# A change to a kernel

A Trainium2 kernel in raw Bass. Each change is traced through the code before it is run; then its result is given, and at the end why.

## The inputs

From the reference program:

~~~python
kernel_name = 'mk_adaln_ffn_d1_seqx_r8_3a8685'
~~~

The reference program's inputs, by name, type and shape:

~~~text
x: float32 [32, 32, 512]
itok_B_0_23: int32 [32]
L0_cond_W: float32 [512, 512]
L0_cond_b: float32 [512]
L0_cond_lora_As: float32 [32, 512, 16]
L0_cond_lora_Bs: float32 [32, 16, 512]
L0_ffn_router_w: float32 [512, 16]
L0_ffn_router_b: float32 [16]
L0_ffn_router_bias: float32 [16]
L0_ffn_ew1: float32 [16, 512, 128]
L0_ffn_eb1: float32 [16, 128]
L0_ffn_ew2: float32 [16, 512, 128]
L0_ffn_eb2: float32 [16, 128]
L0_ffn_ew3: float32 [16, 128, 512]
L0_ffn_eb3: float32 [16, 512]
L0_ffn_sw1: float32 [512, 256]
L0_ffn_sb1: float32 [256]
L0_ffn_sw2: float32 [512, 256]
L0_ffn_sb2: float32 [256]
L0_ffn_sw3: float32 [256, 512]
L0_ffn_sb3: float32 [512]
~~~

## The kernel

This version passes the check below. Parts that the changes do not touch are left out, as marked.

~~~python
from contextlib import ExitStack
import concourse.bass as bass
from concourse import mybir
F32 = mybir.dt.float32
F32R = mybir.dt.float32r
I32 = mybir.dt.int32
U32 = mybir.dt.uint32
BF16 = mybir.dt.bfloat16
ALU = mybir.AluOpType
ACT = mybir.ActivationFunctionType
AX = mybir.AxisListType
P = 128
SEQS, SEQ_LEN, DIM = 32, 32, 512
T = SEQS * SEQ_LEN
TILES = T // P
KC = DIM // P
SLOTS, RANK = 32, 16
LORA_SCALE = 32 / RANK
SEQ_PER_GROUP = P // RANK
COLS, QUARTER = 32, P // 32
GROUPS_L = SEQS * RANK // P
GT = T // GROUPS_L
E, INTER, SHARED = 16, 128, 256
GROUPS, PER_GROUP, LIM, K = 4, 4, 2, 2
PAIRS = 4
TOP = 8
BLOCKS = (K * T + E * (P - 1)) // P
FULL = K * T // P
BPAD = 32
W12 = KC * 2 * INTER
IC = SHARED // P
HALF = T // 2
XCHUNKS = GROUPS_L + 1
WARM_UP = 10
LOW_ON_PE = (5, 6, 7)
STACK = 96
# ... lines 37 to 45 left out
LOOP_AT, LEFT_AT, LOW_AT = range(BPAD, BPAD + 3)
STORED_AT = BPAD + 4
LOW_STORED_AT = STORED_AT + TILES // 2 * Y_RING
LOW_BLOCKS = (K * T - T) // P
UPPER_W12 = E // 2 * W12
STAGES = TILES // 2 + 1
assert E // 2 == TILES == 2 * GROUPS_L
assert K <= LIM and 2 * PAIRS == TILES and P == 1 << 7
assert LOOP_END == 28 and DRAINED == UNROLL - 1 == 3 and FULL % UNROLL == 0
def program(nc, x, xT, seq_slot, condWT, cond_b, lora, router_w, router_b, router_bias,
            w12, b12, w3, b3s, sw12, sb12, sw3, out):
    xt_rows = nc.dram_tensor("xt_rows", (T, DIM), F32, kind="Internal").ap()
    y_rows = nc.dram_tensor("y_rows", (K * T + BLOCKS * P, DIM), F32, kind="Internal").ap()
    with ExitStack() as ctx:
        def sb(name, shape, dt=F32):
            return ctx.enter_context(nc.sbuf_tensor(name, shape, dt))
        def sem(name):
            return ctx.enter_context(nc.semaphore(name))
        bank = [ctx.enter_context(nc.psum_tensor(f"bank{i}", [P, 512], F32)) for i in range(8)]
# ... lines 65 to 81 left out
        gate = nc.alloc_sbuf_tensor_at("gate", [P, TILES, STACK], F32, offset=lh_at)
        arena_at = nc.sbuf_base
        sb("arena", [P, ARENA_KIB * 256])
        def at(kib, name, shape, dt=F32):
            return nc.alloc_sbuf_tensor_at(name, shape, dt, offset=arena_at + kib * 1024)
        xT_split = [(at(32 + 8 * g, f"xT_h{g}", [P, 2, KC, P], F32R), at(36 + 8 * g, f"xT_l{g}", [P, 2, KC, P], F32R))
                    for g in range(GROUPS_L)]
        w12_sb = at(0, "w12_sb", [P, E * W12])
        low_sb = at(0, "low_sb", [P, UPPER_W12 + 2 * TILES * DIM])
        diag = at(104, "diag", [P, len(LOW_ON_PE), P])
        condW_split = at(64, "condW_h", [P, KC, DIM], F32R), at(72, "condW_l", [P, KC, DIM], F32R)
        xT_raw = at(80, "xT_raw01", [P, 2, 2, KC, P])
        xT_raw2 = at(164, "xT_raw2", [P, 2, KC, P])
        condW_raw = at(88, "condW_raw", [P, KC, DIM])
        sw12_raw = at(88, "sw12_raw", [P, 2, KC, SHARED])
        w3_sb = at(64, "w3_sb", [P, E * DIM])
        xtT_split = [(at(96, "xtT_h0", [P, KC, HALF], F32R), at(104, "xtT_l0", [P, KC, HALF], F32R)),
                     (at(112, "xtT_h1", [P, KC, HALF], F32R), at(120, "xtT_l1", [P, KC, HALF], F32R))]
        w12_now = at(96, "w12_now", [P, 2, W12])
        x_sb = at(112, "x_sb", [P, TILES, DIM])
        sw12_split = at(128, "sw12_h", [P, 2, KC, SHARED], F32R), at(136, "sw12_l", [P, 2, KC, SHARED], F32R)
        xgT_sb = at(128, "xgT_sb", [P, 2, KC, P])
        y_ring = at(132, "y_ring01", [P, 2, DIM]), at(176, "y_ring23", [P, 2, DIM])
        glT_sb = at(138, "glT_sb", [P, 2, P])
        hT_sb = at(140, "hT_sb", [P, 2, P])
        sw3_raw = at(144, "sw3_raw", [P, IC, DIM])
        sw3_split = at(148, "sw3_h", [P, IC, DIM], F32R), at(144, "sw3_l", [P, IC, DIM], F32R)
        xt_ring = at(148, "xt_ring01", [P, 2, DIM]), at(176, "xt_ring23", [P, 2, DIM])
        lora_raw = at(152, "lora_raw", [P, 2, 2 * DIM])
        loraA_sb = at(160, "loraA_sb", [P, KC, P])
# ... lines 112 to 122 stand in the diff
        ident = sb("ident", [P, P])
        ones = sb("ones", [P, P])
        upper_b = sb("upper_b", [P, P], BF16)
        ones_b = sb("ones_b", [P, P], BF16)
        lmask = sb("lmask", [P, SEQ_PER_GROUP, SEQ_LEN])
        tri16 = sb("tri16", [P, E, E])
        cols_i = sb("cols_i", [P, P], I32)
        cols = sb("cols", [P, BPAD])
        part_i = sb("part_i", [P, 1], I32)
        part16_i = sb("part16_i", [P, 1], I32)
        part16 = sb("part16", [P, 1])
        slot_no_i = sb("slot_no_i", [P, BPAD], I32)
        both = sb("both", [P, E])
        slot_i = sb("slot_i", [P, GROUPS_L], I32)
        slot_f = sb("slot_f", [P, GROUPS_L])
        slot_f2 = sb("slot_f2", [P, GROUPS_L])
        lora_row = sb("lora_row", [P, GROUPS_L], I32)
# ... lines 140 to 142 left out
        sc = sb("sc", [P, TILES, E])
# ... lines 144 to 146 left out
        pick = sb("pick", [P, TILES, K], U32)
        val = sb("val", [P, K, TILES])
# ... lines 149 to 151 left out
        sel = sb("sel", [P, K, TILES, E])
        chosen = sb("chosen", [P, TILES, E], BF16)
        gateT = sb("gateT", [STACK, T], F32R)
# ... lines 155 to 160 left out
        eid_f = sb("eid_f", [1, BPAD])
# ... lines 162 to 169 left out
        need_i = sb("need_i", [1, STAGES], I32)
        eid = sb("eid", [1, BPAD + 4 + STAGES * Y_RING], I32)
        low_base = sb("low_base", [1, E])
        upper_empty = sb("upper_empty", [1, 1])
        rows_stored = [sem(f"rows_stored{n}") for n in range(TILES // 2)]
        rank = lgs
        pos_i = sb("pos_i", [P, K * TILES], I32)
        off_i = sb("off_i", [P, K * TILES], I32)
# ... lines 178 to 184 stand in the diff
        slot_no = sb("slot_no", [P, BPAD])
        seq_in, small_in, x_in, sw3_in = (
            sem("seq_in"), sem("small_in"), sem("x_in"), sem("sw3_in"))
        condW_in = [sem(f"condW_in{k}") for k in range(KC)]
        xT_in = [sem(f"xT_in{c}") for c in range(XCHUNKS)]
        sw12_in, experts_in = sem("sw12_in"), sem("experts_in")
        lora_in = [sem(f"lora_in{g}") for g in range(GROUPS_L)]
        condW_hi, condW_done, rw_hi, rw_done = sem("condW_hi"), sem("condW_done"), sem("rw_hi"), sem("rw_done")
# ... lines 193 to 203 left out
        logits_done, shifted, exp_done, dve_step = sem("logits_done"), sem("shifted"), sem("exp_done"), sem("dve_step")
# ... lines 205 to 207 left out
        b3s_in, b3s_hi, b3s_done, gate_ones = sem("b3s_in"), sem("b3s_hi"), sem("b3s_done"), sem("gate_ones")
        ahead_read, low_known, low_stored = sem("ahead_read"), sem("low_known"), sem("low_stored")
        left_ready, blk_hit_ready, blk_tok_ready, slot_row_ready = (
            sem("left_ready"), sem("blk_hit_ready"), sem("blk_tok_ready"), sem("slot_row_ready"))
        slot_tok_ready, eid_ready, gate_ready, gateT_done, gateT_copied = (
            sem("slot_tok_ready"), sem("eid_ready"), sem("gate_ready"), sem("gateT_done"), sem("gateT_copied"))
# ... lines 214 to 225 left out
        high_in = [sem(f"high_in{n}") for n in range(TILES // 2)]
# ... lines 227 to 233 left out
        def stored(eng, at, least):
            return [eng.value_load(eid[0:1, at + s:at + s + 1], min_val=16 * least // Y_RING,
                                   max_val=16 * -(-BLOCKS // Y_RING)) for s in range(Y_RING)]
        def cond_bank(i):
            return bank[(0, 1, 7)[i % 3]]
        def hidden_bank(u, m):
            return bank[((7, 0), (2, 3), (1, 5), (7, 6))[u][m]]
        def gate_bank(s):
            return bank[2 + s % 2]
        def up_bank(s):
            return bank[(7, 4)[s % 2]]
        def shared_bank(i):
            return bank[(7, 0, 1, 2, 3, 4, 5, 6)[i]]
        def low_tiles(first, i, n=1):
            return low_sb[:, bass.ds(first + i * DIM, n * DIM)]
# ... lines 249 to 254 left out
        def each_group(eng, first, top, group):
            with eng.Fori(first, FULL, UNROLL) as b:
# ... lines 257 to 265 left out
        def load_experts(eng, first, last, w_sb, w):
            n, width = min(EXPERTS_PER_LOAD, last - first), w.shape[-1]
            for e in range(first, last, n):
# ... lines 269 to 274 left out
        def _(sp):
# ... lines 276 to 295 left out
            sp.wait_ge(condW_done, KC)
# ... lines 297 to 310 left out
            first = low_at(sp)
            low_counts = stored(sp, LOW_STORED_AT, LOW_BLOCKS)
            counts = [stored(sp, STORED_AT + n * Y_RING, LOW_BLOCKS) for n in range(TILES // 2)]
            for i in range(TILES):
                sp.wait_ge(y_copied, UNROLL + i)
                sp.dma_start(x_sb[:, i, :], x[i * P:(i + 1) * P, :]).then_inc(x_in, 16)
            by_tile = y_rows[0:K * T, :].rearrange("(k i p) d -> k p i d", k=K, p=P)
# ... lines 318 to 321 left out
            for n in range(TILES // 2):
                sp.dma_start(low_tiles(first, 2 * n, 2).rearrange("p (i d) -> p i d", i=2), by_tile[0][:, 2 * n:2 * n + 2]
                             ).then_inc(low_in, 16)
            for n in range(TILES // 2):
# ... lines 326 to 329 left out
                sp.dma_start(low_tiles(first, TILES + 2 * n, 2).rearrange("p (i d) -> p i d", i=2),
                             by_tile[1][:, 2 * n:2 * n + 2]).then_inc(high_in[n], 16)
            for n in range(TILES):
                sp.wait_ge(acc_done, n + 1)
                sp.dma_start(out[n * P:(n + 1) * P, :], x_sb[:, n, :]).then_inc(out_stored, 16)
            sp.wait_ge(out_stored, 16 * TILES)
        @block.gpsimd
        def _(pool):
            pool.iota(part_i[:], pattern=[[0, 1]], base=0, channel_multiplier=1).then_inc(consts_ready, 1)
            pool.iota(cols_i[:], pattern=[[1, P]], base=0, channel_multiplier=0).then_inc(consts_ready, 1)
            pool.iota(slot_no_i[:], pattern=[[P, BPAD]], base=0, channel_multiplier=1).then_inc(consts_ready, 1)
# ... lines 341 to 356 left out
            pool.tensor_tensor(lmask[:, 0:QUARTER], lmask[:, 0:QUARTER], lmask[:, QUARTER:], ALU.add).then_inc(consts_ready, 1)
            def gather_lora(g):
                if g >= 2:
                    pool.wait_ge(loraA_turned, g - 1)
                    pool.wait_ge(loraB_done, g - 1)
                pool.indirect_dma_start(lora_raw[:, g % 2, :], None, lora,
                                        bass.IndirectOffsetOnAxis(ap=lora_row[:, g:g + 1], axis=0)).then_inc(lora_in[g], 16)
# ... lines 364 to 369 stand in the diff
                               pattern=[[1, P]], channel_multiplier=-1).then_inc(consts_ready, 1)
            pool.tensor_copy(ones_b[:], ones[:]).then_inc(consts_ready, 1)
            pool.affine_select(out=tri16[:], in_=tri16[:], compare_op=ALU.is_gt, fill=0.0, base=0,
                               pattern=[[1, E], [-1, E]], channel_multiplier=0).then_inc(consts_ready, 1)
            gather_lora(2)
            gather_lora(3)
            pool.wait_ge(logits_done, PAIRS)
            pool.memset(gate[:], 0.0).then_inc(pool_step, 1)
# ... lines 378 to 387 stand in the diff
            def gather(b):
                if b >= 4:
                    pool.wait_ge(xg_turned, b - 3)
                pool.indirect_dma_start(xg_sb[:, b % 4, :], None, xt_rows,
                                        bass.IndirectOffsetOnAxis(ap=slot_tok[:, b:b + 1], axis=0)
                                        ).then_inc(gathered[b % 4], 16)
            def scatter(b):
# ... lines 395 to 397 left out
            def group(g):
                for b in range(g * UNROLL, (g + 1) * UNROLL):
                    if b + AHEAD < BPAD:
# ... lines 401 to 420 left out
        def _(act):
# ... lines 422 to 428 left out
            def hi_lora(g):
# ... lines 430 to 432 left out
                act.copy(loraA_sb[:], bank[5][:].rearrange("p (k r) -> p k r", k=KC)).then_inc(loraA_copied, 1)
# ... lines 434 to 436 left out
            def hi_lhT(g):
                act.wait_ge(lh_masked, g + 1)
                if g >= 1:
                    act.wait_ge(cond_done, 2 * g)
                act.copy(lhT_split[0][:, 0:P], lhT_sb[:, 0:P]).then_inc(lhT_hi, 1)
            def hi_xtT(i):
# ... lines 443 to 447 left out
                act.copy(xtT_whole[i % 2][:], bank[2 + i % 2][:].rearrange("p (k t) -> p k t", k=KC)).then_inc(xt_whole, 1)
# ... lines 449 to 454 left out
            def copy_lgT(q):
                act.wait_ge(lgT_done, q + 1)
                act.activation(lgT[:], bank[6][:, 0:2 * P], ACT.Identity, bias=rb_col[:, 0:1]).then_inc(lgT_copied, 1)
# ... lines 458 to 466 left out
            hi_condW(3)
            hi_xT(2)
            hi_lora(0)
            hi_lhT(0)
            for i in range(TILES):
                g = i // 2 + 1
                if i in (2, 4, 6):
                    copy_lgT((i - 2) // 2)
                if i % 2 == 0 and g < GROUPS_L:
                    hi_lora(g)
                if i in (3, 5, 7):
                    exps((i - 3) // 2)
                if i % 2 == 1 and g < GROUPS_L:
                    hi_lhT(g)
                hi_xtT(i)
                if i % 2 == 0 and g + 2 < XCHUNKS:
                    hi_xT(g + 2)
                if i == 1:
                    load_experts(act, 0, E // 2, w12_sb, w12)
                if i in (3, 4):
                    if i == 3:
                        act.wait_ge(sw12_in, 16)
                    act.copy(sw12_split[0][:, i - 3], sw12_raw[:, i - 3]).then_inc(sw12_hi, 1)
            copy_lgT(PAIRS - 1)
            exps(PAIRS - 1)
            for s in range(2, XT_RING):
                act.wait_ge(xt_stored[s], 16 * TILES // XT_RING)
            def gate_silu(u):
                act.wait_ge(sh_gate_done, u + 1)
                if u >= 2:
                    act.wait_ge(sh_hidden, u - 1)
                act.activation(sg_sb[:, u % 2, :], hidden_bank(u, 0)[:], ACT.Silu,
                               bias=sb12_sb[:, 0, u % IC:u % IC + 1]).then_inc(sh_silu, 1)
            def hi_hs(u):
# ... lines 501 to 508 stand in the diff
            for s in range(2):
# ... lines 510 to 519 stand in the diff
            def expert_of(b):
                return act.value_load(eid[0:1, bass.ds(b, 1)], min_val=0, max_val=E - 1)
            def take_w12(b, s, e):
                if not (isinstance(b, int) and b < 2):
                    act.wait_ge(up_half, b - 1)
                act.copy(w12_now[:, s % 2, :], w12_sb[:, bass.ds(e * W12, W12)]).then_inc(w12_ready, 1)
            def take_b12(b, s, e):
                if not (isinstance(b, int) and b < 2):
                    act.wait_ge(h_ready, b - 1)
                act.copy(b12_now[:, s % 2, :], b12_sb[:, bass.ds(2 * e, 2)]).then_inc(b12_ready, 1)
# ... lines 530 to 532 left out
                act.activation(glT_sb[:, s % 2, :], gate_bank(s)[:, 0:P], ACT.Silu, bias=b12_now[:, s % 2, 0:1]
                               ).then_inc(act_ready, 1)
            def steps(b, s):
                e = expert_of(b + 2)
                copy_xgT(b + 2, s + 2)
                take_w12(b + 2, s + 2, e)
                silu(b + 1, s + 1)
                take_b12(b + 2, s + 2, e)
# ... lines 541 to 550 stand in the diff
            for n in range(2):
# ... lines 552 to 557 stand in the diff
            def group(b):
                for s in range(UNROLL):
                    steps(b + s, s)
            def drain(n):
                for s in range(n):
                    if s + 2 < n:
                        e = expert_of(top + (UNROLL + s + 2))
                        copy_xgT(top + (UNROLL + s + 2), s + 2)
                        take_w12(top + (UNROLL + s + 2), s + 2, e)
                    if s + 1 < n:
                        silu(top + (UNROLL + s + 1), s + 1)
                    if s + 2 < n:
                        take_b12(top + (UNROLL + s + 2), s + 2, e)
            each_group(act, 0, top, group)
            drained(act, left, drain)
            for n, i in enumerate(LOW_ON_PE):
                act.activation(diag[:, n, :], ident[:], ACT.Copy, scale=val[:, 0, i:i + 1]).then_inc(diag_ready, 1)
        @block.vector
        def _(dve):
            made = [0]
            def then(ins):
                made[0] += 1
                ins.then_inc(dve_step, 1)
                dve.wait_ge(dve_step, made[0])
            def over_tiles(ap, n=TILES):
                return ap.unsqueeze(1).to_broadcast([P, n, E])
            def over_experts(ap, n=TILES):
                return ap.unsqueeze(2).to_broadcast([P, n, E])
            dve.memset(lhT_sb[:, 0:P], 0.0).then_inc(zeros_ready, 1)
            dve.wait_ge(consts_ready, 3)
            then(dve.tensor_scalar(part16_i[:], part_i[:], RANK - 1, None, ALU.bitwise_and))
# ... lines 589 to 591 left out
            then(dve.tensor_scalar(slot_f2[:], slot_f[:], float(RANK), None, ALU.mult))
            dve.tensor_scalar(lora_row[:], slot_f2[:], part16[:, 0:1], None, ALU.add).then_inc(lora_row_ready, 1)
            def rest(lo, whole, hi, made_sem):
                dve.tensor_tensor(lo, whole, hi.bitcast(F32), ALU.subtract).then_inc(made_sem, 1)
            def lo_condW(k):
                dve.wait_ge(condW_hi, k + 1)
                rest(condW_split[1][:, k, :], condW_raw[:, k, :], condW_split[0][:, k, :], condW_done)
# ... lines 599 to 606 left out
            def mask_lh(g):
                dve.wait_ge(lh_done, g + 1)
                halves = "p (h t) -> p h t"
                dve.tensor_tensor(lhT_sb[:, 0:P].rearrange(halves, h=2),
                                  bank[4][:, 0:P // 2].unsqueeze(1).to_broadcast([P, 2, P // 2]),
                                  lmask[:, 0:QUARTER].rearrange("p q r -> p (q r)").rearrange(halves, h=2), ALU.mult
# ... lines 613 to 615 left out
            def add_cond(i):
# ... lines 617 to 619 left out
                dve.tensor_tensor(xt_place(i), cond_bank(i)[:], condb_sb[:], ALU.add).then_inc(xt_ready, 1)
            def lo_xtT(i):
                dve.wait_ge(xtT_hi, i + 1)
                n, t = i * P // HALF, i * P % HALF
                rest(xtT_split[n][1][:, :, t:t + P], xtT_whole[i % 2][:], xtT_split[n][0][:, :, t:t + P], xtT_done)
            lg = bank[6][:, 2 * P:3 * P].rearrange("p (i e) -> p i e", e=E)
            def shift_logits(q):
                tiles = slice(2 * q, 2 * q + 2)
                dve.wait_ge(logits_done, q + 1)
                then(dve.tensor_reduce(red[:, tiles], lg[:, tiles], AX.X, ALU.max))
                dve.tensor_tensor(lgs[:, tiles], lg[:, tiles], over_experts(red[:, tiles], 2), ALU.subtract).then_inc(shifted, 1)
            def choose(q):
                tiles = slice(2 * q, 2 * q + 2)
                dve.wait_ge(exp_done, q + 1)
                then(dve.tensor_reduce(red[:, tiles], ex[:, tiles], AX.X, ALU.add))
                then(dve.reciprocal(red2[:, tiles], red[:, tiles]))
                then(dve.tensor_tensor(tmp[:, tiles], ex[:, tiles], over_experts(red2[:, tiles], 2), ALU.mult))
                then(dve.tensor_tensor(sc[:, tiles], tmp[:, tiles], over_tiles(rbias_sb[:], 2), ALU.add))
                for i in range(2 * q, 2 * q + 2):
                    made[0] += 1
                    dve.max(best[:, i], sc[:, i]).then_inc(dve_step, 1)
                dve.wait_ge(dve_step, made[0])
                for i in range(2 * q, 2 * q + 2):
                    made[0] += 1
                    dve.max_index(best_at[:, i], best[:, i], sc[:, i]).then_inc(dve_step, 1)
                dve.wait_ge(dve_step, made[0])
                for k, order in enumerate((ALU.min, ALU.max)):
                    then(dve.tensor_tensor(pick[:, tiles, k], best_at[:, tiles, 0], best_at[:, tiles, 1], order))
                by_pick = [P, K, 2, E]
                then(dve.tensor_tensor(sel[:, :, tiles], pick[:, tiles].rearrange("p i k -> p k i").unsqueeze(3).to_broadcast(by_pick),
                                       cols_i[:, 0:E].unsqueeze(1).unsqueeze(1).to_broadcast(by_pick), ALU.is_equal))
                dve.tensor_tensor(chosen[:, tiles], sel[:, 0, tiles], sel[:, 1, tiles], ALU.add).then_inc(chosen_ready, 1)
            lo_condW(0)
            dve.wait_ge(first_hi, 1)
            rest(xT_split[0][1][:, 0, 0:KC // 2], xT_raw[:, 0, 0, 0:KC // 2], xT_split[0][0][:, 0, 0:KC // 2], first_done)
            dve.wait_ge(xT_hi, 1)
            rest(xT_split[0][1][:, 0, KC // 2:], xT_raw[:, 0, 0, KC // 2:], xT_split[0][0][:, 0, KC // 2:], xT_done)
            lo_condW(1)
            lo_xT(1)
            lo_condW(2)
            lo_condW(3)
# ... lines 661 to 667 stand in the diff
            dve.wait_ge(pool_step, 8)
            dve.tensor_reduce(both[:], tmp[:].rearrange("p j e -> p e j"), AX.X, ALU.add).then_inc(both_ready, 1)
            dve.wait_ge(both_ready, 1)
            dve.wait_ge(small_in, 16 * 6)
            dve.tensor_copy(rw_split[:, :, 0, :], rw_raw[:]).then_inc(rw_hi, 1)
            dve.wait_ge(rw_hi, 1)
            rest(rw_split[:, :, 1, :], rw_raw[:], rw_split[:, :, 0, :], rw_done)
            for i in range(TILES):
# ... lines 676 to 683 stand in the diff
                if i % 2 == 0 and g < GROUPS_L:
# ... lines 685 to 693 stand in the diff
                    rest(sw12_split[1][:, i - 3], sw12_raw[:, i - 3], sw12_split[0][:, i - 3], sw12_done)
            def hidden(u):
                dve.wait_ge(sh_up_done, u + 1)
                dve.wait_ge(sh_silu, u + 1)
                n, c = u // IC, u % IC
                dve.scalar_tensor_tensor(out=hsT_sb[:, c, n * HALF:(n + 1) * HALF], in0=hidden_bank(u, 1)[:],
                                         scalar=sb12_sb[:, 1, c:c + 1], in1=sg_sb[:, u % 2, :],
                                         op0=ALU.add, op1=ALU.mult).then_inc(sh_hidden, 1)
            dve.wait_ge(consts_ready, 8)
            choose(PAIRS - 2)
            shift_logits(PAIRS - 1)
            choose(PAIRS - 1)
            lo_xtT(TILES - 1)
            hidden(0)
            dve.wait_ge(counts_done, 1)
            then(dve.tensor_scalar(padded_i[:], bank[6][:, 3 * P:3 * P + E], float(P - 1), None, ALU.add))
            then(dve.tensor_scalar(padded[:], padded_i[:], -P, None, ALU.bitwise_and))
            dve.wait_ge(consts_ready, 8)
            then(dve.tensor_tensor(ncmp[:], padded[:].unsqueeze(1).to_broadcast([P, E, E]), tri16[:], ALU.mult))
            then(dve.tensor_reduce(base[:], ncmp[:], AX.X, ALU.add))
            dve.wait_ge(ranks_done, 1)
            then(dve.tensor_tensor(rank[:], bank[4][:, 0:P].rearrange("p (i e) -> p i e", e=E), over_tiles(base[:]), ALU.add))
            then(dve.tensor_tensor(selpos[:], sel[:], rank[:].unsqueeze(1).to_broadcast([P, K, TILES, E]), ALU.mult))
            with nc.allow_low_precision(reason="positions are whole numbers below 2 ** 13"):
                then(dve.tensor_reduce(pos_i[:], selpos[:].rearrange("p k i e -> p (k i) e"), AX.X, ALU.add))
            then(dve.tensor_scalar(blk_i[:], pos_i[:], P.bit_length() - 1, None, ALU.arith_shift_right))
            then(dve.tensor_scalar(off_i[:], pos_i[:], P - 1, None, ALU.bitwise_and))
# ... lines 721 to 726 stand in the diff
                                  cols_i[:].unsqueeze(1).to_broadcast(by_offset), ALU.is_equal).then_inc(onehots_ready, 1)
            sel_sc = ncmp[:].rearrange("p a b -> p (a b)").rearrange("p (k i e) -> p k i e", k=K, e=E)
            then(dve.tensor_tensor(sel_sc, sel[:], sc[:].unsqueeze(1).to_broadcast([P, K, TILES, E]), ALU.mult))
            then(dve.tensor_reduce(val[:], sel_sc, AX.X, ALU.add))
# ... lines 731 to 743 stand in the diff
            then(dve.tensor_reduce(eid_f[:], ecmp, AX.X, ALU.add))
            then(dve.tensor_scalar(nused[:], ends[0:1, E - 1:E], 1.0 / P, None, ALU.mult))
            dve.tensor_scalar(eid[0:1, LEFT_AT:LEFT_AT + 1], nused[:], DRAINED, None, ALU.bitwise_and).then_inc(left_ready, 1)
            then(dve.tensor_scalar(ngroups[:], nused[:], LOOP_END, None, ALU.bitwise_and))
            then(dve.tensor_copy(top_f[:], ngroups[:]))
            then(dve.tensor_scalar(eid[0:1, LOOP_AT:LOOP_AT + 1], top_f[:], float(UNROLL), None, ALU.subtract))
# ... lines 750 to 758 stand in the diff
            LAST, LOW = TILES // 2 - 1, TILES // 2
            then(dve.tensor_scalar(used[:], padded[0:1, :], 0, None, ALU.is_gt))
            then(dve.tensor_tensor(low_base[:], used[:], base[0:1, :], ALU.mult))
            then(dve.tensor_tensor(need_e[:], rank[0:1, 2:TILES:2, :], used[:].unsqueeze(1).to_broadcast([1, LAST, E]), ALU.mult))
            then(dve.tensor_reduce(need[:, LOW:], low_base[:], AX.X, ALU.max))
            then(dve.tensor_reduce(need[:, 0:LAST], need_e[:], AX.X, ALU.max))
            then(dve.tensor_copy(need[:, LAST:LOW], ends[0:1, E - 1:E]))
            then(dve.tensor_scalar(need_i[:], need[:], float(P - 1), None, ALU.add))
            then(dve.tensor_scalar(need_i[:], need_i[:], P.bit_length() - 1, None, ALU.arith_shift_right))
            then(dve.tensor_tensor(upper_empty[:], ends[0:1, E - 1:E], ends[0:1, E // 2 - 1:E // 2], ALU.is_equal))
            then(dve.tensor_scalar(eid[0:1, LOW_AT:LOW_AT + 1], upper_empty[:], float(UPPER_W12), None, ALU.mult))
            then(dve.tensor_copy(need[:], need_i[:]))
            then(dve.tensor_tensor(stored_i[:], need[:].unsqueeze(2).to_broadcast([1, STAGES, Y_RING]),
                                   slots_back[:].unsqueeze(1).to_broadcast([1, STAGES, Y_RING]), ALU.add))
            dve.tensor_scalar(eid[0:1, STORED_AT:STORED_AT + STAGES * Y_RING], stored_i[:].rearrange("p a s -> p (a s)"),
                              2, 4, ALU.arith_shift_right, ALU.logical_shift_left).then_inc(low_known, 1)
            hidden(3)
            def times_up(b, s):
                dve.wait_ge(up_half, b + 1)
                dve.wait_ge(act_ready, b + 1)
                dve.scalar_tensor_tensor(out=hT_sb[:, s % 2, :], in0=up_bank(s)[:, 0:P], scalar=b12_now[:, s % 2, 1:2],
                                         in1=glT_sb[:, s % 2, :], op0=ALU.add, op1=ALU.mult).then_inc(h_ready, 1)
            def copy_y(b, s):
# ... lines 782 to 784 left out
                dve.tensor_copy(y_place(s), bank[5 + s % 2][:]).then_inc(y_copied, 1)
# ... lines 786 to 794 left out
            def rest_b3s():
                dve.wait_ge(b3s_hi, 1)
                dve.tensor_tensor(b3s_split[32:64, :], b3s_raw[32:64, :], b3s_split[32:64, :].bitcast(F32), ALU.subtract
                                  ).then_inc(b3s_done, 1)
            for b in range(2 * UNROLL):
# ... lines 800 to 812 left out
                if b == 6:
                    first = low_at(dve)
            def group(b):
                for s in range(UNROLL):
                    times_up(b + (s + 1), s + 1)
                    copy_y(b + s, s)
            def drain(n):
                for s in range(n):
                    if s + 1 < n:
                        times_up(top + (UNROLL + s + 1), s + 1)
                    copy_y(top + (UNROLL + s), s)
# ... lines 824 to 860 stand in the diff
            def product(out, a, b, start, stop):
                for n, (p, q) in enumerate(((0, 0), (0, 1), (1, 0))):
                    mm = pe.matmul(out, a[p], b[q], start=(start and n == 0), stop=(stop and n == 2))
                return mm
            def xT_tile(k, i):
                return [part[:, i % 2, k, :] for part in xT_split[i // 2]]
            def cond_w_first():
# ... lines 868 to 872 left out
                pe.wait_ge(condW_done, 1)
# ... lines 874 to 876 left out
            def cond_w(i, first, last):
                if i == 0 and first == KC // 2:
                    pe.wait_ge(xT_done, 1)
                if first == 0:
# ... lines 881 to 883 left out
                for k in range(first, last):
                    if i == 0:
                        pe.wait_ge(condW_done, k + 1)
                    product(cond_bank(i)[:], xT_tile(k, i), [part[:, k, :] for part in condW_split],
                            start=(k == 0), stop=False)
            def turn_lora(g):
                pe.wait_ge(lora_in[g], 16)
                for k in range(KC):
                    mm = pe.transpose(bank[5][:, k * P:(k + 1) * P], lora_raw[:, g % 2, k * P:(k + 1) * P], ident[:])
                mm.then_inc(loraA_turned, 1)
            def lora_h(g):
# ... lines 895 to 898 left out
                for k in range(KC):
                    for c in range(QUARTER):
                        cols, t = slice(c * COLS, (c + 1) * COLS), c % 2 * P // 2
                        mm = pe.matmul(bank[4][cols, 0:P // 2], loraA_sb[:, k, cols],
                                       xT_place(g)[:, c // 2, k, t:t + P // 2], start=(k == 0), stop=(k == KC - 1))
                mm.then_inc(lh_done, 1)
            def cond_lora(g):
                pe.wait_ge(lhT_done, g + 1)
                pe.wait_ge(loraB_done, g + 1)
                for n, (p, q) in enumerate(((0, 0), (0, 1), (1, 0))):
                    for i in range(2 * g, 2 * g + 2):
                        rows = slice(i % 2 * P // 2, (i % 2 + 1) * P // 2)
                        mm = pe.matmul(cond_bank(i)[:], lhT_split[p][rows, 0:P], loraB_split[q][rows, g % 2, :],
                                       start=False, stop=(n == 2))
                        if n == 2:
                            mm.then_inc(cond_done, 1)
            def turn_xt(i):
# ... lines 916 to 918 left out
                for k in range(KC):
                    mm = pe.transpose(bank[2 + i % 2][:, k * P:(k + 1) * P], xt_place(i)[:, k * P:(k + 1) * P], ident[:])
                mm.then_inc(xt_turned, 1)
            def logits_turned(q):
# ... lines 923 to 925 left out
                for i in range(2):
                    for k in range(KC):
                        mm = pe.matmul(bank[6][k * COLS:(k + 1) * COLS, i * P:(i + 1) * P],
                                       rw_split[:, k].rearrange("p m e -> p (m e)").bitcast(F32), xtT_whole[i][:, k, :],
                                       start=True, stop=True)
                mm.then_inc(lgT_done, 1)
            def logits(q):
# ... lines 933 to 935 left out
                for i in range(2 * q, 2 * q + 2):
                    mm = pe.matmul(bank[6][:, 2 * P + i * E:2 * P + (i + 1) * E], lgT[:, (i % 2) * P:(i % 2 + 1) * P],
                                   both[:], start=True, stop=True)
                mm.then_inc(logits_done, 1)
            def shared_up(u, parts=(0, 1), first=0, last=KC):
                n, c = u // IC, u % IC
                if first == 0:
                    pe.wait_ge(xtT_done, (n + 1) * TILES // 2)
                if u == 3 and first == 0 and parts[0] == 0:
                    pe.wait_ge(sh_hidden, 1)
                for m in parts:
                    if u == 3 and m == 1:
                        pe.wait_ge(slot_tok_ready, 1)
                    for k in range(first, last):
                        mm = product(hidden_bank(u, m)[:], [part[:, m, k, c * P:(c + 1) * P] for part in sw12_split],
                                     [part[:, k, :] for part in xtT_split[n]], start=(k == 0), stop=(k == KC - 1))
                    if last == KC:
                        mm.then_inc((sh_gate_done, sh_up_done)[m], 1)
            pe.wait_ge(zeros_ready, 1)
            for _ in range(WARM_UP):
                pe.matmul(bank[7][:, 0:P], lhT_sb[:, 0:P], lhT_sb[:, 0:P], start=True, stop=True)
# ... lines 957 to 965 left out
            for i in range(TILES):
# ... lines 967 to 979 left out
                if i % 2 == 0 and g < GROUPS_L:
                    turn_lora(g)
                if i % 2 == 1 and g < GROUPS_L:
# ... lines 983 to 991 left out
            logits_turned(PAIRS - 1)
            shared_up(0, (1,), KC // 2, KC - 1)
            logits(PAIRS - 1)
            shared_up(0, (1,), KC - 1, KC)
            shared_up(1, (0,))
            pe.wait_ge(chosen_ready, PAIRS)
            pe.wait_ge(consts_ready, 8)
            counts = bank[6][:, 3 * P:3 * P + E]
            for i in range(TILES):
                mm = pe.matmul(counts, ones_b[:], chosen[:, i, :], start=(i == 0), stop=(i == TILES - 1))
            mm.then_inc(counts_done, 1)
            pe.matmul(bank[4][:, 0:P], upper_b[:], chosen[:].rearrange("p i e -> p (i e)"), start=True, stop=False)
            for i in range(TILES - 1):
                n = TILES - 1 - i
                mm = pe.matmul(bank[4][:, (i + 1) * E:P], ones_b[:], chosen[:, i, :].unsqueeze(1).to_broadcast([P, n, E]),
                               start=False, stop=(i == TILES - 2))
            mm.then_inc(ranks_done, 1)
# ... lines 1009 to 1019 stand in the diff
            shared_up(3, (0,))
            shared_up(3, (1,), 0, KC - 1)
            def turn_xg(b, s):
                pe.wait_ge(gathered[s % 4], ((b - s % 4) + 4) * 4)
                for k in range(KC):
                    mm = pe.transpose(bank[s % 2][:, k * P:(k + 1) * P], xg_sb[:, s % 4, k * P:(k + 1) * P], ident[:])
                mm.then_inc(xg_turned, 1)
            def expert_of(b):
                return pe.value_load(eid[0:1, bass.ds(b, 1)], min_val=0, max_val=E - 1)
            def up(b, s):
# ... lines 1030 to 1035 left out
                for m, (half, half_done) in enumerate(((gate_bank(s), gate_half), (up_bank(s), up_half))):
                    for k in range(KC):
                        mm = pe.matmul(half[:, 0:P], w12_now[:, s % 2, (2 * k + m) * INTER:(2 * k + m + 1) * INTER],
                                       xgT_sb[:, s % 2, k, :], start=(k == 0), stop=(k == KC - 1))
                    mm.then_inc(half_done, 1)
            def down(b, s):
                e = expert_of(b)
# ... lines 1043 to 1047 left out
                pe.matmul(bank[5 + s % 2][:], hT_sb[:, s % 2, :], w3_sb[:, bass.ds(e * DIM, DIM)],
# ... lines 1049 to 1055 left out
            pe.wait_ge(gate_ready, 1)
            pe.wait_ge(sh_hidden, 3)
            for i in range(TILES):
                mm = pe.transpose(bank[4 + i // 4][0:STACK, (i % 4) * P:(i % 4 + 1) * P], gate[:, i, :], ident[:])
                if i % 4 == 3:
                    mm.then_inc(gateT_done, 1)
# ... lines 1062 to 1065 left out
            for b in range(UNROLL):
# ... lines 1067 to 1071 left out
                if b == 2:
                    pe.wait_ge(low_known, 1)
                    first = low_at(pe)
# ... lines 1075 to 1095 left out
            for i in range(TILES):
                if shared_bank(i) in (bank[5], bank[6]):
# ... lines 1098 to 1101 left out
                mm = pe.matmul(shared_bank(i)[:], gateT[:, i * P:(i + 1) * P], b3s_split[:], start=False,
                               stop=(i not in LOW_ON_PE))
                if i in LOW_ON_PE:
# ... lines 1105 to 1107 left out
                    mm = pe.matmul(shared_bank(i)[:], diag[:, n, :], low_tiles(first, i), start=False, stop=True)
                mm.then_inc(shared_done, 1)
def kernel(x, itok_B_0_23, L0_cond_W, L0_cond_b, L0_cond_lora_As, L0_cond_lora_Bs, L0_ffn_router_w,
# ... lines 1111 to 1118 left out
    xf = np.asarray(x).reshape(T, DIM)
# ... lines 1120 to 1123 left out
    laid = {
        "x": xf,
        "xT": xf.reshape(TILES, P, KC, P).transpose(0, 3, 2, 1),
        "seq_slot": np.repeat(np.asarray(itok_B_0_23), RANK).reshape(GROUPS_L, P).T,
        "condWT": np.asarray(L0_cond_W).T.reshape(KC, P, DIM),
# ... lines 1129 to 1135 left out
        "b12": np.stack([np.asarray(L0_ffn_eb1).T, np.asarray(L0_ffn_eb2).T], axis=-1).reshape(P, 2 * E),
# ... lines 1137 to 1139 left out
        "sb12": np.stack([np.asarray(L0_ffn_sb1).reshape(IC, P).T, np.asarray(L0_ffn_sb2).reshape(IC, P).T], axis=1),
# ... lines 1141 to 1148 left out
    args.append(nc.dram_tensor("out_0", (T, DIM), F32, kind="ExternalOutput").ap())
# ... lines 1150 to 1152 left out
~~~

## The check

Each version is built for the chip and then run in the instruction-level simulator with its race detector on. The run must end, and the outputs must be finite and agree with the reference within bounds. A version can fail by a data race, a semaphore race, a deadlock, NaN or inf, wrong values, a read of memory that it has not written, or a refusal by the build. The simulator fills memory that was never written with NaN and refuses most reads of bytes that still belong to an earlier tile.

## Change 1, to the kernel above

~~~diff
--- before.py
+++ after.py
@@ -112,11 +112,11 @@
         xtT_whole = (at(162, "xtT_whole0", [P, KC, P]),
                      nc.alloc_sbuf_tensor_at("xtT_whole1", [P, KC, P], F32, offset=whole_at))
         loraB_split = at(168, "loraB_h", [P, 2, DIM], F32R), at(172, "loraB_l", [P, 2, DIM], F32R)
-        onehot_off = at(152, "onehot_off", [P, K * TILES, P], F32R)
+        onehot_off = at(152, "onehot_off", [P, K * TILES, P], BF16)
         hsT_sb = at(160, "hsT_sb", [P, IC, T])
         hsT_split = at(152, "hsT_h", [P, IC, T], F32R), at(160, "hsT_l", [P, IC, T], F32R)
-        blk_tok = at(168, "blk_tok", [P, K * TILES, BPAD], F32R)
-        blk_hit = at(172, "blk_hit", [P, K * TILES, BPAD])
+        blk_tok = at(168, "blk_tok", [P, K * TILES, 2, BPAD], BF16)
+        blk_hit = at(172, "blk_hit", [P, K * TILES, BPAD], BF16)
         selpos = at(170, "selpos", [P, K, TILES, E])
         xg_sb = at(168, "xg_sb", [P, 4, DIM])
         sg_sb = at(176, "sg_sb", [P, 2, HALF])
@@ -178,7 +178,10 @@
         blk_i = sb("blk_i", [P, K * TILES], I32)
         spent = ex[:].rearrange("p i e -> p (i e)")
         slot_f32, slot_empty = spent[:, 0:BPAD], spent[:, BPAD:2 * BPAD]
-        pair_row = sb("pair_row", [P, K * TILES])
+        tile_digit = sb("tile_digit", [P, K * TILES])
+        part_f = sb("part_f", [P, 1])
+        slot_no_pad = sb("slot_no_pad", [P, BPAD])
+        slot_high = sb("slot_high", [P, BPAD])
         slot_pair = sb("slot_pair", [P, BPAD], I32)
         slot_tok = sb("slot_tok", [P, BPAD], I32)
         slot_row = sb("slot_row", [P, BPAD], I32)
@@ -364,6 +367,7 @@
             pool.wait_ge(lora_row_ready, 1)
             gather_lora(0)
             gather_lora(1)
+            pool.wait_ge(condW_done, KC)
             pool.affine_select(out=tmp[:], in_=tmp[:], compare_op=ALU.not_equal, fill=1.0, base=0,
                                pattern=[[-E, TILES], [-1, E]], channel_multiplier=1).then_inc(pool_step, 1)
             pool.affine_select(out=upper_b[:], in_=ones[:], compare_op=ALU.is_gt, fill=0.0, base=0,
@@ -378,10 +382,6 @@
             pool.wait_ge(pool_step, 9)
             pool.memset(gate[:, :, E:E + 1], 1.0).then_inc(gate_ones, 1)
             pool.memset(gate[:, :, 32 + E:32 + E + 1], 1.0).then_inc(gate_ones, 1)
-            by_block = [P, K * TILES, BPAD]
-            pool.wait_ge(blk_hit_ready, 1)
-            pool.tensor_tensor(blk_tok[:], blk_hit[:], pair_row[:].unsqueeze(2).to_broadcast(by_block), ALU.mult
-                               ).then_inc(blk_tok_ready, 1)
             pool.wait_ge(slot_tok_ready, 1)
             for s in range(XT_RING):
                 pool.wait_ge(xt_stored[s], 16 * TILES // XT_RING)
@@ -501,8 +501,11 @@
                 act.wait_ge(sh_hidden, u + 1)
                 n, c = u // IC, u % IC
                 act.copy(hsT_split[0][:, c, n * HALF:(n + 1) * HALF], hsT_sb[:, c, n * HALF:(n + 1) * HALF]).then_inc(hs_hi, 1)
-            for u in range(3):
-                gate_silu(u)
+            gate_silu(0)
+            gate_silu(1)
+            act.wait_ge(blk_hit_ready, 1)
+            act.activation(blk_tok[:, :, 1, :], blk_hit[:], ACT.Copy, scale=part_f[:, 0:1]).then_inc(blk_tok_ready, 1)
+            gate_silu(2)
             act.wait_ge(slots_done, 1)
             hi_hs(0)
             hi_hs(1)
@@ -510,10 +513,8 @@
                 act.wait_ge(xt_stored[s], 16 * TILES // XT_RING)
             act.wait_ge(sw3_in, 16)
             act.copy(sw3_split[0][:], sw3_raw[:]).then_inc(sw3_hi, 1)
-            hi_hs(2)
             act.wait_ge(b3s_in, 16)
             act.copy(b3s_split[:], b3s_raw[:]).then_inc(b3s_hi, 1)
-            gate_silu(3)
             def copy_xgT(b, s):
                 act.wait_ge(xg_turned, b + 1)
                 act.copy(xgT_sb[:, s % 2], bank[s % 2][:].rearrange("p (k t) -> p k t", k=KC)).then_inc(xgT_copied, 1)
@@ -541,10 +542,13 @@
             act.wait_ge(eid_ready, 1)
             act.wait_ge(experts_in, 16 * ((E + E // 2) // EXPERTS_PER_LOAD + E // 2 // 2))
             act.wait_ge(sh_up_done, IC)
-            for b in range(2):
-                e = expert_of(b)
-                take_w12(b, b, e)
-                take_b12(b, b, e)
+            e = expert_of(0)
+            take_w12(0, 0, e)
+            take_b12(0, 0, e)
+            gate_silu(3)
+            e = expert_of(1)
+            take_w12(1, 1, e)
+            take_b12(1, 1, e)
             act.wait_ge(sh_up_done, 2 * IC)
             copy_xgT(0, 0)
             copy_xgT(1, 1)
@@ -552,6 +556,7 @@
                 act.wait_ge(gateT_done, n + 1)
                 act.copy(gateT[:, n * 512:(n + 1) * 512], bank[4 + n][0:STACK, :]).then_inc(gateT_copied, 1)
             silu(0, 0)
+            hi_hs(2)
             hi_hs(3)
             top = last_group(act)
             left = blocks_left(act)
@@ -661,7 +666,9 @@
             lo_xT(2)
             then(dve.tensor_copy(cols[:], cols_i[:, 0:BPAD]))
             then(dve.tensor_copy(slot_no[:], slot_no_i[:]))
-            then(dve.tensor_scalar(pair_row[:], slot_no[:, 0:K * TILES], float(-K * T), None, ALU.add))
+            then(dve.tensor_copy(part_f[:], part_i[:]))
+            then(dve.tensor_scalar(tile_digit[:], cols[:, 0:K * TILES], float(TILES), None, ALU.add))
+            then(dve.tensor_scalar(slot_no_pad[:], slot_no[:], float(K * T + T), None, ALU.add))
             lo_lora(0)
             dve.wait_ge(consts_ready, 5)
             mask_lh(0)
@@ -676,8 +683,8 @@
                 if i % 2 == 0:
                     add_cond(i)
                     add_cond(i + 1)
-                if i in (3, 5, 7):
-                    shift_logits((i - 3) // 2)
+                if i == TILES - 1:
+                    shift_logits(PAIRS - 2)
                 if i in (4, 6):
                     choose((i - 4) // 2)
                 g = i // 2 + 1
@@ -685,9 +692,13 @@
                     lo_lora(g)
                 if i % 2 == 1 and g < GROUPS_L:
                     mask_lh(g)
+                if i in (3, 5):
+                    shift_logits((i - 3) // 2)
+                if i == 5:
+                    lo_xtT(3)
                 if i % 2 == 0 and g + 2 < XCHUNKS:
                     lo_xT(g + 2)
-                if i >= 1:
+                if i >= 1 and i != 4:
                     lo_xtT(i - 1)
                 if i in (3, 4):
                     dve.wait_ge(sw12_hi, i - 2)
@@ -721,6 +732,9 @@
             NJ = K * TILES
             dve.tensor_tensor(blk_hit[:], blk_i[:].unsqueeze(2).to_broadcast([P, NJ, BPAD]),
                               cols_i[:, 0:BPAD].unsqueeze(1).to_broadcast([P, NJ, BPAD]), ALU.is_equal).then_inc(blk_hit_ready, 1)
+            dve.wait_ge(blk_hit_ready, 1)
+            dve.tensor_tensor(blk_tok[:, :, 0, :], blk_hit[:], tile_digit[:].unsqueeze(2).to_broadcast([P, NJ, BPAD]), ALU.mult
+                              ).then_inc(blk_tok_ready, 1)
             for j in range(0, NJ, NJ // 2):
                 by_offset = [P, NJ // 2, P]
                 dve.tensor_tensor(onehot_off[:, j:j + NJ // 2], off_i[:, j:j + NJ // 2].unsqueeze(2).to_broadcast(by_offset),
@@ -731,13 +745,9 @@
             then(dve.tensor_tensor(sc[:], sel_sc[:, 0], sel_sc[:, 1], ALU.add))
             hidden(1)
             dve.wait_ge(slots_done, 1)
-            then(dve.tensor_copy(slot_pair[:], bank[6][:, 0:BPAD]))
+            then(dve.tensor_scalar(slot_high[:], bank[6][:, 0:BPAD], float(P), None, ALU.mult))
+            then(dve.tensor_tensor(slot_pair[:], slot_high[:], bank[6][:, BPAD:2 * BPAD], ALU.add))
             dve.tensor_scalar(slot_tok[:], slot_pair[:], T - 1, None, ALU.bitwise_and).then_inc(slot_tok_ready, 1)
-            dve.wait_ge(gate_ones, 2)
-            twice = gate[:, :, 0:64].rearrange("p i (m c) -> p i m c", m=2)[:, :, :, 0:E].bitcast(F32R)
-            then(dve.tensor_copy(twice, sc[:].unsqueeze(2).to_broadcast([P, TILES, 2, E])))
-            dve.tensor_tensor(gate[:, :, 64:64 + E].bitcast(F32R), sc[:], gate[:, :, 0:E], ALU.subtract).then_inc(gate_ready, 1)
-            hidden(2)
             then(dve.tensor_tensor(ends[:], base[:], padded[:], ALU.add))
             then(dve.tensor_tensor(ecmp, ends[0:1, :].unsqueeze(1).to_broadcast([1, BPAD, E]),
                                    slot_no[0:1, 0:BPAD].unsqueeze(2).to_broadcast([1, BPAD, E]), ALU.is_le))
@@ -750,9 +760,14 @@
             then(dve.tensor_scalar(eid[:, 0:BPAD], eid_f[:], float(E - 1), None, ALU.min))
             dve.wait_ge(left_ready, 1)
             dve.engine_nop().then_inc(eid_ready, 1)
-            then(dve.tensor_scalar(slot_f32, slot_pair[:], float(K * T), None, ALU.add))
+            dve.wait_ge(gate_ones, 2)
+            twice = gate[:, :, 0:64].rearrange("p i (m c) -> p i m c", m=2)[:, :, :, 0:E].bitcast(F32R)
+            then(dve.tensor_copy(twice, sc[:].unsqueeze(2).to_broadcast([P, TILES, 2, E])))
+            dve.tensor_tensor(gate[:, :, 64:64 + E].bitcast(F32R), sc[:], gate[:, :, 0:E], ALU.subtract).then_inc(gate_ready, 1)
+            hidden(2)
+            then(dve.tensor_scalar(slot_f32, slot_pair[:], float(-T), None, ALU.add))
             then(dve.tensor_scalar(slot_empty, slot_pair[:], 0.0, None, ALU.is_equal))
-            then(dve.tensor_tensor(slot_empty, slot_empty, slot_no[:], ALU.mult))
+            then(dve.tensor_tensor(slot_empty, slot_empty, slot_no_pad[:], ALU.mult))
             then(dve.tensor_tensor(slot_row[:], slot_f32, slot_empty, ALU.add))
             dve.engine_nop().then_inc(slot_row_ready, 1)
             then(dve.tensor_scalar(slots_back[:], cols[0:1, 0:Y_RING], -1.0, float(Y_RING - 1), ALU.mult, ALU.add))
@@ -824,37 +839,45 @@
             each_group(dve, 2 * UNROLL, top, group)
             drained(dve, left, drain)
             dve.wait_ge(x_in, 16 * TILES)
+            added = {}
+            def add(i, ins):
+                made[0] += 1
+                added[i] = made[0]
+                ins.then_inc(dve_step, 1)
+            def add_low(i):
+                add(i, dve.scalar_tensor_tensor(out=x_sb[:, i, :], in0=low_tiles(first, i), scalar=val[:, 0, i:i + 1],
+                                                in1=x_sb[:, i, :], op0=ALU.mult, op1=ALU.add))
+            def add_high(i):
+                dve.wait_ge(high_in[i // 2], 16)
+                if i in added:
+                    dve.wait_ge(dve_step, added[i])
+                add(i, dve.scalar_tensor_tensor(out=x_sb[:, i, :], in0=low_tiles(first, TILES + i), scalar=val[:, 1, i:i + 1],
+                                                in1=x_sb[:, i, :], op0=ALU.mult, op1=ALU.add))
             def add_shared(i):
                 dve.wait_ge(shared_done, i + 1)
+                dve.wait_ge(dve_step, added[i])
                 dve.tensor_tensor(x_sb[:, i, :], x_sb[:, i, :], shared_bank(i)[:], ALU.add).then_inc(acc_done, 1)
-            def add_low(i):
-                then(dve.scalar_tensor_tensor(out=x_sb[:, i, :], in0=low_tiles(first, i), scalar=val[:, 0, i:i + 1],
-                                              in1=x_sb[:, i, :], op0=ALU.mult, op1=ALU.add))
-            def add_high(i):
-                dve.wait_ge(high_in[i // 2], 16)
-                then(dve.scalar_tensor_tensor(out=x_sb[:, i, :], in0=low_tiles(first, TILES + i), scalar=val[:, 1, i:i + 1],
-                                               in1=x_sb[:, i, :], op0=ALU.mult, op1=ALU.add))
             dve.wait_ge(low_in, 16 * TILES // 2)
             add_low(0)
+            add_low(1)
             add_high(0)
+            add_high(1)
             add_shared(0)
-            add_low(1)
-            add_high(1)
+            add_low(2)
             add_shared(1)
-            add_low(2)
             add_high(2)
+            add_low(3)
             add_shared(2)
-            add_low(3)
             add_high(3)
+            add_low(4)
             add_shared(3)
-            add_low(4)
             add_high(4)
+            add_high(5)
             add_shared(4)
-            add_high(5)
+            add_high(6)
             add_shared(5)
-            add_high(6)
+            add_high(7)
             add_shared(6)
-            add_high(7)
             add_shared(7)
         @block.tensor
         def _(pe):
@@ -1009,11 +1032,11 @@
             shared_up(1, (1,))
             shared_up(2, (0,))
             shared_up(2, (1,), 0, KC // 2)
-            pe.wait_ge(blk_tok_ready, 1)
+            pe.wait_ge(blk_tok_ready, 2)
             for j in range(K * TILES):
                 if j % TILES == 0:
                     pe.wait_ge(onehots_ready, j // TILES + 1)
-                mm = pe.matmul(bank[6][:, 0:BPAD], onehot_off[:, j, :], blk_tok[:, j, :],
+                mm = pe.matmul(bank[6][:, 0:2 * BPAD], onehot_off[:, j, :], blk_tok[:, j].rearrange("p d b -> p (d b)"),
                                start=(j == 0), stop=(j == K * TILES - 1))
             mm.then_inc(slots_done, 1)
             shared_up(2, (1,), KC // 2, KC)
~~~

### Trace

1. Hunks in order.
- `onehot_off`, `blk_tok` and `blk_hit` become BF16; `blk_tok` gains a digit dimension of 2.
- `pair_row` goes; `tile_digit`, `part_f`, `slot_no_pad` and `slot_high` come.
- Pool: new `pool.wait_ge(condW_done, KC)` before `affine_select` on `tmp`; its `blk_tok` multiply goes.
- ACT: writes `blk_tok[:, :, 1, :]` after `gate_silu(1)`; `gate_silu(3)` moves between `take_b12(0)` and `expert_of(1)`; `hi_hs(2)` moves behind `silu(0, 0)`.
- DVE: new constants; `shift_logits` 0 and 1 after `mask_lh`; `lo_xtT(3)` from i=4 to i=5; `blk_tok[:, :, 0, :]`; digits joined; `eid` before the gate and `hidden(2)`; new `slot_row` arithmetic; tail adds use deferred waits on `dve_step`.
- PE: waits `blk_tok_ready` 2 and writes `bank[6][:, 0:64]`.

2. Arena bytes. `onehot_off` is 16·128·2 = 4 KiB at 152..156. `blk_tok` is 16·2·32·2 = 2 KiB at 168..170. `selpos` is 1 KiB at 170, `blk_hit` 1 KiB at 172. None overlap. The earlier owner of 168..176 is `loraB_split`, read by PE in `cond_lora`. DVE itself already overwrites it with `selpos` and `blk_hit`, behind the cond additions, and ACT's new write follows `blk_hit_ready` from DVE. The later owner is `xg_sb`: Pool waits `slot_tok_ready`, which follows `slots_done`, which follows both `blk_tok` writes and therefore both reads of `blk_hit`. Closed. New small tensors add about 260 bytes net per partition.

3. Are the numbers the same? `tile_digit` column j is j+8, from 8 to 23, exact in BF16; `part_f` is 0 to 127, exact too. PE accumulates one-hot products in fp32: columns 0:32 hold j+8 and 32:64 hold p. `slot_high` = (j+8)·128, so `slot_pair` = 128j + p + 1024. First pair: 1024; middle, j=8, p=5: 2053; last: 3071. `& 1023` gives 0, 5, 1023, the right tokens. Row: `slot_pair - T` gives 0, 1029, 2047. Empty slot: −1024 + (slot_no + 3072) = slot_no + 2048. The old form gave pair−2048+2048 and slot_no+2048: identical. Zero still marks only empty slots, since a real pair is at least 1024.

4. Operand legality. The matmul has BF16 on both sides, moving width 64, output fp32 in one bank. `slot_pair` takes one SBUF and one PSUM input, within the Trainium skill's PSUM rule of one PSUM tensor input for VectorE. The ACT Copy takes a `[P,1]` fp32 scale, as the table of `diag` copies does. BF16 outputs of `is_equal` and `mult` are whole numbers in range. `rearrange("p d b -> p (d b)")` merges contiguous dims (32·1, 64 total).

5. Who writes before reading? `part_f` is made inside `then`, long before DVE raises `blk_hit_ready`; ACT waits on that. `tile_digit` reads `cols` after its `then`; `slot_no_pad` reads `slot_no` after its own. DVE's read of `blk_hit` follows `dve.wait_ge(blk_hit_ready, 1)`. `slot_high` is read after `then`. Closed.

6. `blk_tok_ready`: one increment from ACT, one from DVE, total 2, and the only wait wants 2. No subset meets it. The two writes are disjoint 64-byte runs.

7. Bank 6. Do the 64 columns hit live data? Counts at 384.. were read by DVE for `padded_i` before `blk_tok_ready`; logits at 256.. were read by the shifts earlier. After `slots_done`, DVE reads bank 6 twice, both waited, then raises `slot_tok_ready`; `shared_up(3, (1,))` waits for that before writing bank 6. Closed.

8. Does the slot chain deadlock? ACT needs `sh_gate_done` 2 for `gate_silu(1)`, given by PE's `shared_up(1, (0,))` before the counts. Then `blk_hit_ready` from DVE needs counts and ranks, which PE issues before its `blk_tok_ready` wait. `gate_silu(2)` needs `sh_hidden` 1, from `hidden(0)` earlier. DVE's `hidden(1)` needs `sh_silu` 2. All progress.

9. Pool's new wait. `condW_done` reaches 4 at `lo_condW(3)`, which precedes DVE's `pool_step` 8 wait. DVE's `consts_ready` 5 wait can be satisfied before the new stop: three increments (`upper_b`, `ones_b`, `tri16`) lie after it, and 8−3 = 5 lie before. ACT's `hi_condW(3)` precedes `hi_lora(0)`. No cycle.

10. DVE loop. `lo_xtT` order at i=1..: 0, 1, 2, none at 4, then 3 and 4 at i=5, 5, 6, and 7 after. Order kept, so `xtT_hi` counts match. At i=4 DVE waits `sw12_hi` 2, which ACT issues after `hi_xtT(4)`; that one shares `xtT_whole[0]` with tile 2, finished at i=3. `hi_xtT(5)` wants tile 3 gone; ACT first runs `exps(1)`, needing `shifted` 2, which DVE issues just before `lo_xtT(3)`. At i=3 `mask_lh(2)` now precedes `shift_logits(0)`: `lora_h(2)` needs `hi_lora(2)`, issued by ACT at i=2 before `exps(0)`. At i=5 `hi_lora(3)` is from ACT's i=4. PE's loop waits are partly left out; nothing printed closes a cycle.

11. `gate_silu(3)` reads bank 7, and `up_bank(0)` is bank 7. `take_w12(0)` now precedes that read, so `w12_ready` no longer implies it. `up(0)` reads `xgT_sb`, written by `copy_xgT(0, 0)`, which is behind `gate_silu(3)` on ACT, and the skill's PSUM page calls ScalarE's queue strict FIFO. The lines of `up` holding the waits are left out, but its operand comes only from that copy. `w12_now` at 96..104 overlays `xtT_h0`, read by u=0,1; `act.wait_ge(sh_up_done, IC)` covers both. `sg_sb` slot 1 was freed by `sh_hidden` 2 inside `gate_silu`.

12. `hi_hs(2)` later: count order stays 0,1,2,3. It needs `sh_hidden` 3. ACT first passes `gateT_done`, which PE raises after `gate_ready` and `sh_hidden` 3; DVE reaches both right after `eid_ready`, waiting only `gate_ones`, `sh_up_done` 3 and `sh_silu` 3. `silu(0, 0)` needs PE only. A DVE wait for `hs_hi` 3 placed among its first blocks would still be met, because nothing before `hi_hs(2)` on ACT needs `times_up`. `gate_silu(3)` gets its `sh_hidden` 2 from `hidden(1)`.

13. DVE reorder. Could `ecmp` overwrite `sc` before the gate copy? `ecmp` spans 512 elements on one partition, `sc` has 128, so it cannot be a view of `sc`; its definition is left out. `slot_f32` and `slot_empty` use `ex`, whose last reader was `choose`. `eid` is still raised after `left_ready`.

14. Tail. Order: low0, low1, high0, high1, sh0, low2, sh1, high2, low3, sh2, high3, low4, sh3, high4, high5, sh4, high6, sh5, high7, sh6, sh7. Each `add_high(i)` for i ≤ 4 waits `added[i]` from its low; for 5..7 there is none and PE supplies the low part through `diag`. Each `add_shared(i)` waits the latest `added[i]`. All increments of `dve_step` come from DVE's own in-order queue. `acc_done` rises in tile order 0..7, matching SP's `n + 1`.

15. Weighing. No certain fault appears. The riskiest new access is `up(0)` writing bank 7 against `gate_silu(3)`, closed by `copy_xgT(0, 0)` standing behind it on ACT. The remaining doubt lies in left-out PE waits around the reordered loop and in the placement of `ecmp`. The forecast is a pass.

Verdict before the run: it passes the check (chance of passing: 85 in 100).

### Result

The version deadlocked.

~~~text
DeadlockException: Deadlock detected!
simulate(): machine quiescent with 14 timeline(s) still parked — deadlock:
  Core 0: ACT waits for DVE, DVE waits for ACT.
  The program has branches, so an instruction said to be still to come may never run.
  Core 0: ACT is stuck at I-973 (Activation, kernel.py:454): shifted (Sem159) is 0 and must be >= 1. DVE I-1606 (TensorTensor, kernel.py:635) would add 1, but comes 2 instructions after I-1602, where DVE is stuck; 3 more instructions would add to it.
  Core 0: DVE is stuck at I-1602 (TensorTensor, kernel.py:600): lhT_hi (Sem139) is 2
~~~

## Trying a fix

The message parks ACT in `exps(0)` at `shifted` 0, needing 1, and DVE at `lhT_hi` 2; its needed count is cut off, but is likely 3, for `mask_lh(2)`. At i=3 the change puts `mask_lh(g)`, g=2, ahead of `shift_logits(0)`, the first increment of `shifted`. The third `lhT_hi` comes from `hi_lhT(2)`, which ACT issues at i=3 only after `exps(0)`. Each engine thus waits for what the other has queued behind its own wait. The moved `shift_logits` line set this off; i=5 has the same cycle between `mask_lh(3)` and `exps(1)`. A repair must put both engines in one order. Moving `shift_logits` back would undo part of the change, so ACT should run `hi_lhT` before `exps`, which cures both places.

~~~diff
--- before.py
+++ after.py
@@ -475,8 +475,8 @@
                 if i % 2 == 0 and g < GROUPS_L:
                     hi_lora(g)
+                if i % 2 == 1 and g < GROUPS_L:
+                    hi_lhT(g)
                 if i in (3, 5, 7):
                     exps((i - 3) // 2)
-                if i % 2 == 1 and g < GROUPS_L:
-                    hi_lhT(g)
                 hi_xtT(i)
                 if i % 2 == 0 and g + 2 < XCHUNKS:
~~~

`hi_lhT(2)` needs `lh_masked` 3, raised inside `mask_lh(2)`, and `cond_done` 4, already needed for `add_cond(3)`. It then frees DVE to reach `shift_logits(0)` and so `exps(0)`. The same order holds at i=5, and `choose` still follows its `exps`. No count or byte changes. The new risk is a left-out PE wait around `lora_h(3)`, or a later fault in the reordered shared-expert part that the deadlock hid; neither is visible, so a pass is likely. Chance of passing: 85 in 100.

The patched version passed the check.

The run confirms the swap at i = 3 and i = 5, in the simulator; the patched version was not run on a chip. It cures the fault with no added wait. All of change 1 stays; given up is ACT's freedom to run `exps` ahead of `hi_lhT`. The forecast's "`lh_masked` 3, raised inside `mask_lh(2)`" and "`cond_done` 4, already needed for `add_cond(3)`" guess at left-out lines.

## Why change 1 failed

The deciding rule, from the message and the code: two in-order streams must not each wait for an increment that the other issues only behind its own wait. Before the change, DVE ran `shift_logits(0)` ahead of `mask_lh(2)`, so ACT's old order was safe.

A chip would hang too: the Trainium skill's page on debugging hangs names unsatisfiable semaphore waits as a cause.

The trace in hindsight. Step 10 went wrong. It looked at `mask_lh(2)`, now ahead of the moved `shift_logits(0)`, and closed it with "`lora_h(2)` needs `hi_lora(2)`, issued by ACT at i=2 before `exps(0)`". That covers only what must happen before the mask. It assumed without a check that `mask_lh` needs nothing further from ACT.

Printed code pointed the other way. `hi_lhT` writes `lhT_split[0]` and raises `lhT_hi`; `cond_lora` waits for `lhT_done` and reads both parts of `lhT_split`; and `rest` makes a low part on DVE from the high one. So DVE could be expected to wait for `hi_lhT(2)`. The lines that hold this wait are left out, but the message shows DVE stuck on `lhT_hi` at 2. The ACT loop of the failing version has `exps((i - 3) // 2)` ahead of `hi_lhT(g)`. Asking who consumes `lhT_hi` would have led to the cycle.

The step's remark on i = 5 has the same gap: it checks `hi_lora(3)` and not `hi_lhT(3)`. Its sentence "nothing printed closes a cycle" and the pass in step 15 rest on the same omission.

To carry over. When a change moves one engine's signalling work behind a helper that trades semaphores both ways with another engine, list every wait of that helper, the return half included, and check that the other engine issues each matching increment before it waits for the moved signal.
